# A change to a kernel

A Trainium2 kernel in Tile for eight cores. Each change is traced through the code before it is run; then its result is given, and at the end why.

## The inputs

From the reference program:

~~~python
kernel_name = 'mk_seq_postln_d2_jaxref_r8_8be355'
~~~

The reference program's inputs, by name, type and shape, before any split over the cores:

~~~text
L0_attn_x: bfloat16 [16, 256, 128]
L0_attn_Wqkv: bfloat16 [128, 384]
L0_attn_Wo: bfloat16 [128, 128]
L0_attn_bo: bfloat16 [128]
L0_ffn_router_weight: bfloat16 [128, 8]
L0_ffn_gate_up_proj: bfloat16 [8, 128, 256]
L0_ffn_gate_up_proj_bias: bfloat16 [8, 256]
L0_ffn_down_proj: bfloat16 [8, 128, 128]
L0_ffn_down_proj_bias: bfloat16 [8, 128]
L1_attn_Wq: bfloat16 [256, 128]
L1_attn_Wk: bfloat16 [256, 128]
L1_attn_Wv: bfloat16 [128, 128]
L1_attn_Wo: bfloat16 [128, 128]
L1_ffn_gate_w: bfloat16 [8, 128]
L1_ffn_ln_gamma: bfloat16 [128]
L1_ffn_ln_beta: bfloat16 [128]
L1_ffn_fc1s: bfloat16 [8, 512, 128]
L1_ffn_b1s: bfloat16 [8, 512]
L1_ffn_fc2s: bfloat16 [8, 128, 512]
L1_ffn_b2s: bfloat16 [8, 128]
~~~

## The kernel

This version passes the check below.

~~~python
import numpy as np
import ml_dtypes
from contextlib import ExitStack
from concourse import libnrt, mybir
from concourse import replica_groups as rgroups
F32 = mybir.dt.float32
BF16 = mybir.dt.bfloat16
F16 = mybir.dt.float16
AF = mybir.ActivationFunctionType
OP = mybir.AluOpType
AX = mybir.AxisListType
EN = mybir.EngineType
QK_LIM = 4.0
GROUPS = [list(range(8))]
NEG = -1.0e30
LN_EPS = 1e-5
K_TOP = 512
N_THR = 16
N_ITER = 6
def input_shard_spec():
    return {"L0_attn_x": (("core_a", "core_b", "hbm"), None, None)}
def _tables():
    p = np.arange(128)
    r = p % 32
    c = np.arange(32)
    zero = np.zeros((128, 32))
    one = np.ones((128, 32))
    full = np.full((128, 32), NEG)
    t0 = {"ident": np.eye(128)}
    t1 = {}
    t1["A32"] = (p[:, None] % 32 == p[None, :] % 32)
    t1["E32"] = (p[:, None] // 32 == p[None, :] // 32)
    tri_gt = (c[None, :] > r[:, None]) * NEG
    tri_lt = (c[None, :] < r[:, None]) * NEG
    t1["maskS"] = np.concatenate([tri_gt, full, zero, tri_gt], 1)
    t1["maskST"] = np.concatenate([tri_lt, zero, full, tri_lt], 1)
    t1["nid32"] = -(r[:, None] == c[None, :]).astype(np.float64)
    t1["ones"] = np.ones((128, 128))
    t2 = {}
    keep = (c[None, :] >= r[:, None]) * 1.0
    t2["mulST"] = np.concatenate([keep, one, zero, keep], 1)
    t2["tri"] = (p[:, None] <= p[None, :])
    sel = np.zeros((128, 8, 128))
    for e in range(8):
        sel[e, e, :] = 1.0
    t2["sel"] = sel.reshape(128, 1024)
    f0 = {}
    half = 4
    inv = 1.0 / 10000.0 ** (np.arange(half, dtype=np.float32) / half)
    t = np.arange(256, dtype=np.float32)
    fr = t[None, :] * inv[(p % 8) // 2][:, None].astype(np.float32)
    f0["cos"] = np.cos(fr)
    t0["sin"] = np.sin(fr)
    f0["hm8"] = (p[:, None] // 8 % 4 == np.arange(4)[None, :])
    f0["onesk"] = np.ones((128, 128))
    f1 = {}
    f1["identf"] = np.eye(128)
    f1["hm4"] = (p[:, None] // 16 % 4 == np.arange(4)[None, :])
    f1["ethr"] = (p[:, None] // 8 == np.arange(16)[None, :])
    f1["tcol"] = (p[:, None] // 8 + 1.0)
    rep = np.zeros((128, 128))
    for q in range(128):
        rep[q % 8, q] = 1.0
    f1["rep8"] = rep
    return t0, t1, t2, f0, f1
def to_physical(arm, logical):
    return libnrt.PhysicalAddress.from_phys(rgroups.logical_to_physical_core_id(logical, arm.node_id_4), node_id=arm.node_id_4)
def _pack(d):
    names, cols, off = {}, [], 0
    for k, v in d.items():
        v = np.asarray(v, dtype=np.float64)
        names[k] = (off, v.shape[1])
        cols.append(v)
        off += v.shape[1]
    return names, np.concatenate(cols, 1)
def kernel(tc, ins, outs):
    nc = tc.nc
    def AP(t):
        return t[tuple(slice(None) for _ in t.shape)]
    out = AP(outs[0])
    V, S, G, T, SY = nc.vector, nc.scalar, nc.gpsimd, nc.tensor, nc.sync
    with ExitStack() as es:
        cp = es.enter_context(tc.sbuf_pool(name="const", bufs=1))
        wp = es.enter_context(tc.sbuf_pool(name="work", bufs=2))
        pp = es.enter_context(tc.psum_pool(name="ps", bufs=1))
        _n = [0]
        def ct(shape, dt, name):
            return cp.tile(shape, dt, name=name, tag=name)
        stream = ["0"]
        def wt(shape, dt, tag, bufs=1):
            _n[0] += 1
            tag = tag + stream[0]
            return wp.tile(shape, dt, name=f"{tag}_{_n[0]}", tag=tag, bufs=bufs)
        def ps1(shape=(128, 512), dt=F32):
            _n[0] += 1
            tag = "pj" + stream[0]
            return pp.tile(list(shape), dt, name=f"{tag}_{_n[0]}", tag=tag, bufs=4)
        tabs = {}
        def load_tab(eng, d, dt, name):
            names, arr = _pack(d)
            dram = nc.inline_tensor(arr.astype(ml_dtypes.bfloat16 if dt == BF16 else np.float32), name=name + "_d")
            t_ = ct([128, arr.shape[1]], dt, name)
            eng.dma_start(out=t_[:], in_=dram[:, :])
            for k, (o, w) in names.items():
                tabs[k] = t_[:, o:o + w]
        t0, t1, t2, f0, f1 = _tables()
        def C(name):
            return tabs[name]
        gubz = ct([128, 2048], BF16, "gubz")
        b1z = ct([128, 4096], BF16, "b1z")
        seven_row = np.zeros((1, 2048))
        seven_row[0, 1::2] = 7.0
        seven_d = nc.inline_tensor(seven_row.astype(ml_dtypes.bfloat16), name="seven_d")
        P = [[ct([128, 2, 8, 256], BF16, f"P{b}{i}") for i in range(2)] for b in range(2)]
        vbd = [[ct([128, 8, 4, 36], BF16, f"vbd{l}{b}") for b in range(2)] for l in range(2)]
        vaug = [ct([128, 2, 4, 36], BF16, f"vaug{b}") for b in range(2)]
        qms = [ct([128, 4, 256], BF16, f"qm{b}") for b in range(2)]
        qms1 = [ct([128, 2, 2, 256], BF16, f"qm1{b}") for b in range(2)]
        for b in range(2):
            V.memset(qms[b][:], 0.0)
        for b in range(2):
            V.memset(vbd[0][b][:], 0.0)
            for h in range(4):
                V.memset(vbd[0][b][32 * h:32 * h + 32, :, :, 32 + h:33 + h], 1.0)
        for b in range(2):
            for t_ in P[b]:
                G.memset(t_[:, :, 2:4, 0:64], 0.0)
                G.memset(t_[:, :, 6:8, 128:192], 0.0)
        G.memset(gubz[:], 0.0)
        xt = ct([128, 4, 128], BF16, "xt")
        SY.dma_start(out=xt[:], in_=AP(ins["L0_attn_x"]).rearrange("b (h p) d -> p (b h) d", p=128))
        wqkv = ct([128, 384], BF16, "wqkv")
        S.dma_start(out=wqkv[:], in_=ins["L0_attn_Wqkv"][:, :])
        load_tab(SY, t0, BF16, "t0")
        load_tab(S, f0, F32, "f0")
        load_tab(SY, t1, BF16, "t1")
        wo = ct([128, 128], BF16, "wo")
        S.dma_start(out=wo[:], in_=ins["L0_attn_Wo"][:, :])
        bo = ct([1, 128], BF16, "bo")
        SY.dma_start(out=bo[:], in_=AP(ins["L0_attn_bo"]).unsqueeze(0))
        load_tab(SY, f1, F32, "f1")
        rw = ct([128, 8], BF16, "rw")
        SY.dma_start(out=rw[:], in_=ins["L0_ffn_router_weight"][:, :])
        SY.dma_start(out=gubz[32:33, :], in_=seven_d[:, :])
        SY.dma_start(out=gubz[0:1, :], in_=AP(ins["L0_ffn_gate_up_proj_bias"]).rearrange("e f -> (e f)").unsqueeze(0))
        gu = ct([128, 8, 256], BF16, "gu")
        SY.dma_start(out=gu[:], in_=AP(ins["L0_ffn_gate_up_proj"]).rearrange("e h f -> h e f"))
        load_tab(SY, t2, BF16, "t2")
        dn = ct([128, 8, 128], BF16, "dn")
        SY.dma_start(out=dn[:], in_=AP(ins["L0_ffn_down_proj"]).rearrange("e i h -> i e h"))
        dnb = ct([8, 128], BF16, "dnb")
        SY.dma_start(out=dnb[:], in_=ins["L0_ffn_down_proj_bias"][:, :])
        gw = ct([8, 128], BF16, "gw")
        SY.dma_start(out=gw[:], in_=ins["L1_ffn_gate_w"][:, :])
        b1 = ct([8, 512], BF16, "b1")
        SY.dma_start(out=b1[:], in_=ins["L1_ffn_b1s"][:, :])
        lng = ct([1, 2, 128], BF16, "lng")
        SY.dma_start(out=lng[:, 0, :], in_=AP(ins["L1_ffn_ln_gamma"]).unsqueeze(0))
        SY.dma_start(out=lng[:, 1, :], in_=AP(ins["L1_ffn_ln_beta"]).unsqueeze(0))
        wqT = ct([128, 1, 256], BF16, "wqT")
        wkT = ct([128, 1, 256], BF16, "wkT")
        wvT = ct([128, 1, 128], BF16, "wvT")
        woT = ct([128, 1, 128], BF16, "woT")
        f1T = ct([128, 1, 4096], BF16, "f1T")
        f2T = ct([128, 4, 1024], BF16, "f2T")
        for t_, n_ in ((wqT, "L1_attn_Wq"), (wkT, "L1_attn_Wk"), (wvT, "L1_attn_Wv"), (woT, "L1_attn_Wo")):
            SY.dma_start_transpose(out=t_[:], in_=ins[n_][:, :])
        SY.dma_start_transpose(out=f1T[:], in_=AP(ins["L1_ffn_fc1s"]).rearrange("n f d -> (n f) d"))
        SY.dma_start_transpose(out=f2T[:], in_=AP(ins["L1_ffn_fc2s"]).rearrange("n d f -> (n d) f"))
        b2bc = ct([128, 8, 128], BF16, "b2bc")
        SY.dma_start(out=b2bc[:], in_=AP(ins["L1_ffn_b2s"]).rearrange("e d -> (e d)").partition_broadcast(128).rearrange("p (e d) -> p e d", e=8))
        ident = C("ident")
        ones256 = C("ones")[:, 0:1].to_broadcast([128, 256])
        identf = C("identf")
        eps_half = ct([128, 2], F32, "eps_half")
        G.memset(eps_half[:], -0.5)
        def late_memsets():
            for b in range(2):
                G.memset(yslow[b][:], 0.0)
            for b in range(2):
                G.memset(qms1[b][:], 0.0)
                v_ = vbd[1][b]
                G.memset(v_[:], 0.0)
                for h in range(4):
                    G.memset(v_[32 * h:32 * h + 32, :, :, 32 + h:33 + h], 1.0)
                G.memset(vaug[b][:, :, :, 32:36], 1.0)
            G.memset(b1z[:], 0.0)
            SY.dma_start(out=b1z[0:1, :], in_=AP(ins["L1_ffn_b1s"]).rearrange("e f -> (e f)").unsqueeze(0))
        wrot = ct([128, 128, 2], BF16, "wrot")
        wq2 = wqkv[:, 0:256].rearrange("p (a b) -> p a b", b=2)
        V.tensor_scalar(out=wrot[:, :, 0], in0=wq2[:, :, 1], scalar1=-1.0, scalar2=None, op0=OP.mult)
        V.tensor_copy(out=wrot[:, :, 1], in_=wq2[:, :, 0])
        wrotf = wrot[:].rearrange("p a b -> p (a b)")
        def transpose2(src, dt, idn):
            pt_ = ps1((128, 256), dt)
            for i in range(2):
                T.transpose(out=pt_[:, 128 * i:128 * i + 128], in_=src[:, i, :], identity=idn)
            return pt_
        def ln(src, dst, want=False):
            mv = wt([128, 2, 2], F32, "mv", 4)
            for i in range(2):
                st6 = wt([128, 6], F32, "st6", 4)
                V.bn_stats(out=st6[:], in_=src[:, i, :])
                V.bn_aggr(out=mv[:, i, :], in_=st6[:])
            ve = wt([128, 2], F32, "ve")
            V.tensor_scalar(out=ve[:], in0=mv[:, :, 1], scalar1=LN_EPS, scalar2=None, op0=OP.add)
            rs = wt([128, 2], F32, "rs", 4)
            G.tensor_tensor(out=rs[:], in0=ve[:], in1=eps_half[:], op=OP.pow)
            for i in range(2):
                V.tensor_scalar(out=dst[:, i, :], in0=src[:, i, :], scalar1=mv[:, i, 0:1], scalar2=rs[:, i:i + 1],
                                op0=OP.subtract, op1=OP.mult)
            return mv, rs
        def make_vbd(dst, xT_, wv, on_act=2):
            xr = wt([128, 8, 4, 32], BF16, "xr")
            V.tensor_copy(out=xr[:], in_=xT_[:].rearrange("p (n r) -> p n r", r=32).unsqueeze(2).to_broadcast([128, 8, 4, 32]))
            for g in range(2):
                pv = ps1((128, 4, 128))
                for n in range(4):
                    T.matmul(out=pv[:, n, :], lhsT=xr[:, 4 * g + n, :, :].rearrange("p h r -> p (h r)"), rhs=wv, start=True, stop=True)
                for h in range(4):
                    r_ = slice(32 * h, 32 * h + 32)
                    o_ = dst[r_, 4 * g:4 * g + 4, :, 8 * h:8 * h + 8]
                    i_ = pv[r_, :, :].rearrange("p n (j c) -> p n j c", j=4)[:, :, :, 8 * h:8 * h + 8]
                    if h < on_act:
                        S.copy(out=o_, in_=i_)
                    else:
                        V.tensor_copy(out=o_, in_=i_)
        def pv_matmuls(jp, y, Pt, vb, va):
            for jj in range(2):
                j = 2 * jp + jj
                for hf in range(2):
                    nk = 4 * hf + 4
                    for kt in range(nk):
                        T.matmul(out=y[:, hf, j, :], lhsT=Pt[:, jj, kt, 128 * hf:128 * hf + 128],
                                 rhs=vb[:, kt, j, :], start=(kt == 0), stop=(kt == nk - 1 and va is None))
                    if va is not None:
                        if hf == 1:
                            T.matmul(out=y[:, hf, j, :], lhsT=C("ones"), rhs=va[:, 0, j, :], start=False, stop=False)
                        T.matmul(out=y[:, hf, j, :], lhsT=C("tri"), rhs=va[:, hf, j, :], start=False, stop=True)
        def normalise(y, den, dst):
            r = wt([128, 2, 4, 4], F32, "recip")
            V.reciprocal(out=r[:], in_=den)
            V.tensor_tensor(out=dst[:].rearrange("p f (j h d) -> p (f j) h d", j=4, h=4),
                            in0=y[:].rearrange("p f j c -> p (f j) c")[:, :, 0:32].rearrange("p g (h d) -> p g h d", h=4),
                            in1=r[:].rearrange("p f j h -> p (f j) h").unsqueeze(3).to_broadcast([128, 8, 4, 8]), op=OP.mult)
        scale = 8.0 ** -0.5
        last = {}
        x3Ts = {}
        xTs, x1, x2, x3, stat3, sc, kw, zT = {}, {}, {}, {}, {}, {}, {}, {}
        mine = ct([8, 513], F32, "mine")
        def stage_a():
            q0s, q1s, us, ws = {}, {}, {}, {}
            for b in range(2):
                stream[0] = str(b)
                xT = xTs[b] = ct([128, 256], BF16, f"xT{b}")
                pt = transpose2(xt[:, 2 * b:2 * b + 2, :], BF16, ident)
                if b == 0:
                    V.tensor_copy(out=xT[:], in_=pt[:])
                else:
                    S.copy(out=xT[:], in_=pt[:])
            for b in range(2):
                stream[0] = str(b)
                q1 = ps1((128, 2, 256))
                for c in range(2):
                    T.matmul(out=q1[:, c, :], lhsT=wrotf[:, 128 * c:128 * c + 128], rhs=xTs[b][:], start=True, stop=True)
                q1s[b] = wt([128, 2, 256], BF16, "wbs", 2)
                S.copy(out=q1s[b][:], in_=q1[:])
            for b in range(2):
                stream[0] = str(b)
                q0s[b] = ps1((128, 2, 256))
                for c in (1, 0):
                    T.matmul(out=q0s[b][:, c, :], lhsT=wqkv[:, 128 * c:128 * c + 128], rhs=xTs[b][:], start=True, stop=True)
            for b in range(2):
                V.tensor_reduce(out=qkmax[:, b:b + 1], in_=q1s[b][:].rearrange("p c t -> p (c t)"), axis=AX.X, op=OP.max, apply_absolute_value=True)
            guard()
            for b in range(2):
                stream[0] = str(b)
                us[b] = wt([128, 2, 256], BF16, "sl", 2)
                ws[b] = wt([128, 2, 256], BF16, "up", 2)
                kT = kTs[b] = ct([128, 256], BF16, f"kT{b}")
                V.tensor_tensor(out=us[b][:], in0=q0s[b][:], in1=C("cos").unsqueeze(1).to_broadcast([128, 2, 256]), op=OP.mult)
                V.tensor_tensor(out=ws[b][:], in0=q1s[b][:], in1=C("sin").unsqueeze(1).to_broadcast([128, 2, 256]), op=OP.mult)
                V.tensor_tensor(out=kT[:], in0=us[b][:, 1, :], in1=ws[b][:, 1, :], op=OP.add)
                for j in range(4):
                    r_ = slice(32 * j, 32 * j + 32)
                    V.tensor_tensor(out=qms[b][r_, j, :], in0=us[b][r_, 0, :], in1=ws[b][r_, 0, :], op=OP.add)
                kds[b] = make_bd(kT[:], "kd", V, V, S, S)
            for b in range(2):
                stream[0] = str(b)
                make_vbd(vbd[0][b], xTs[b], wqkv[:, 256:384], 3)
        def make_bd(src, tag, *engines):
            bd = wt([128, 8, 4, 32], BF16, tag)
            for h in range(4):
                eng = engines[h]
                o_ = bd[:, :, h, :]
                i_ = src.rearrange("p (n r) -> p n r", r=32)
                m_ = C("hm8")[:, h:h + 1]
                if eng is S:
                    S.activation(out=o_, in_=i_, func=AF.Copy, scale=m_)
                else:
                    eng.tensor_scalar(out=o_, in0=i_, scalar1=m_, scalar2=None, op0=OP.mult)
            return bd
        def row_max(b):
            qf = wt([128, 256], BF16, "x1T")
            km = wt([128, 4, 256], BF16, "km")
            V.memset(km[:], 0.0)
            for j in range(4):
                r_ = slice(32 * j, 32 * j + 32)
                V.tensor_copy(out=qf[r_, :], in_=qms[b][r_, j, :])
                V.tensor_copy(out=km[r_, j, :], in_=kTs[b][r_, :])
            bdq = make_bd(qf[:], "bdq", V, V, V, V)
            nms = []
            for jp in range(2):
                mx = wt([128, 2, 8], F32, "mx", 2)
                for p in range(4):
                    W = 64 * p + 64
                    for jj in range(2):
                        s = ps1((128, 512))
                        for a in range(2):
                            T.matmul(out=s[:, a * W:a * W + W], lhsT=bdq[:, 2 * p + a, :, :].rearrange("p h r -> p (h r)"),
                                     rhs=km[:, 2 * jp + jj, 0:W], start=(a == 0), stop=False)
                        T.matmul(out=s[:, 0:2 * W].rearrange("p (a w) -> p a w", a=2)[:, :, W - 64:W], lhsT=ident,
                                 rhs=C("maskS").rearrange("p (a w) -> p a w", a=2), start=False, stop=True)
                        V.tensor_reduce(out=mx[:, jj, 2 * p:2 * p + 2], in_=s[:, 0:2 * W].rearrange("p (a w) -> p a w", a=2),
                                        axis=AX.X, op=OP.max)
                nm = wt([128, 2, 8, 32], BF16, "nm", 2)
                nms.append(nm)
                V.tensor_tensor(out=nm[:].rearrange("p j n r -> p (j n) r"), in0=C("nid32").unsqueeze(1).to_broadcast([128, 16, 32]),
                                in1=mx[:].rearrange("p j n -> p (j n)").unsqueeze(2).to_broadcast([128, 16, 32]), op=OP.mult)
            return nms
        def softmax_attention(b, nms, dst):
            y = ps1((128, 2, 4, 36))
            for jp in range(2):
                Pt = P[b][jp]
                for p in range(4):
                    W = 256 - 64 * p
                    q_lo = 64 * p
                    for jj in range(2):
                        st = ps1((128, 512))
                        if nms is not None:
                            T.matmul(out=st[:, 0:2 * W], lhsT=C("E32"),
                                     rhs=nms[jp][:, jj, 2 * p:8, :].rearrange("p n r -> p (n r)").unsqueeze(1).to_broadcast([128, 2, W]), start=True, stop=False)
                        for a in range(2):
                            T.matmul(out=st[:, a * W:a * W + W], lhsT=kds[b][:, 2 * p + a, :, :].rearrange("p h r -> p (h r)"),
                                     rhs=qms[b][:, 2 * jp + jj, q_lo:256], start=(nms is None and a == 0), stop=False)
                        last["a_pe"] = T.matmul(out=st[:, 0:2 * W].rearrange("p (a w) -> p a w", a=2)[:, :, 0:64], lhsT=ident,
                                                rhs=C("maskST").rearrange("p (a w) -> p a w", a=2), start=False, stop=True)
                        last["a_act"] = S.activation(out=Pt[:, jj, 2 * p:2 * p + 2, q_lo:256], in_=st[:, 0:2 * W].rearrange("p (a w) -> p a w", a=2),
                                                     func=AF.Exp, scale=scale)
                pv_matmuls(jp, y, Pt, vbd[0][b], None)
            normalise(y, y[:, :, :, 32:36], dst)
        kTs, kds = {}, {}
        qkmax = ct([128, 2], F32, "qkmax")
        yslow = [ct([128, 2, 128], BF16, f"yslow{b}") for b in range(2)]
        unsafe = ct([128, 1], mybir.dt.uint8, "unsafe")
        uflag = ct([128, 1], mybir.dt.int32, "uflag")
        def guard():
            stream[0] = "0"
            ok = ct([128, 2], F32, "ok")
            V.tensor_scalar(out=ok[:], in0=qkmax[:], scalar1=QK_LIM, scalar2=None, op0=OP.is_le)
            pk = ps1((128, 2))
            T.matmul(out=pk[:], lhsT=C("onesk"), rhs=ok[:], start=True, stop=True)
            V.tensor_scalar(out=uflag[:], in0=pk[:, 0:1], scalar1=pk[:, 1:2], scalar2=255.5, op0=OP.add, op1=OP.is_lt)
        def fallback():
            flag = nc.values_load(uflag[0:1, 0:1], engines=(EN.PE, EN.Activation, EN.DVE))
            V.tensor_copy(out=unsafe[:], in_=uflag[:])
            with tc.If(flag != 0, preferred_fallthrough_block=False):
                for b in range(2):
                    stream[0] = str(b)
                    softmax_attention(b, row_max(b), yslow[b])
        def stage_a2(b):
            stream[0] = str(b)
            xT = xTs[b]
            y_sb = ct([128, 2, 128], BF16, f"y_sb{b}")
            softmax_attention(b, None, y_sb)
            V.copy_predicated(y_sb[:].rearrange("p i d -> p (i d)"), unsafe[:].to_broadcast([128, 256]), yslow[b][:].rearrange("p i d -> p (i d)"))
            ptb = transpose2(y_sb, BF16, ident)
            yT = wt([128, 256], BF16, "yT")
            S.copy(out=yT[:], in_=ptb[:])
            r0 = ps1((128, 2, 128))
            for i in range(2):
                T.matmul(out=r0[:, i, :], lhsT=xT[:, 128 * i:128 * i + 128], rhs=ident, start=True, stop=False)
                T.matmul(out=r0[:, i, :], lhsT=C("ones")[0:1, :], rhs=bo[:], start=False, stop=False)
                T.matmul(out=r0[:, i, :], lhsT=yT[:, 128 * i:128 * i + 128], rhs=wo[:], start=False, stop=True)
            x1[b] = ct([128, 2, 128], F32, f"x1{b}")
            ln(r0, x1[b])
        par = {}
        def params():
            rwf = par["rwf"] = ct([128, 8], F32, "rwf")
            G.tensor_copy(out=rwf[:], in_=rw[:])
            dnbs = par["dnbs"] = ct([8, 128], BF16, "dnbs")
            G.tensor_scalar(out=dnbs[:], in0=dnb[:], scalar1=1.702, scalar2=None, op0=OP.mult)
        def params2():
            pt = ps1((128, 512), BF16)
            for c in range(4):
                T.transpose(out=pt[:, 8 * c:8 * c + 8], in_=b1[:, 128 * c:128 * c + 128], identity=ident[0:8, 0:8])
            T.transpose(out=pt[:, 32:40], in_=gw[:], identity=ident[0:8, 0:8])
            for c in range(2):
                T.transpose(out=pt[:, 40 + 2 * c:41 + 2 * c], in_=lng[:, c, :], identity=ident[0:1, 0:1])
            allT = ct([128, 44], F32, "allT")
            V.tensor_copy(out=allT[:, 0:40], in_=pt[:, 0:40])
            par["b1T"] = allT[:, 0:32].rearrange("p (c e) -> p c e", c=4)
            V.tensor_copy(out=allT[:, 40:42], in_=pt[:, 40:44].rearrange("p (a b) -> p a b", b=2)[:, :, 0])
            par["gwT"] = allT[:, 32:40]
            par["lgT"] = allT[:, 40:42]
            gwsq = ct([8, 128], F32, "gwsq")
            G.tensor_tensor(out=gwsq[:], in0=gw[:], in1=gw[:], op=OP.mult)
            bsq = ct([8, 1], F32, "bsq")
            V.reduce_sum(out=bsq[:], in_=gwsq[:], axis=AX.X)
            V.tensor_scalar(out=bsq[:], in0=bsq[:], scalar1=130.0, scalar2=1e-30, op0=OP.mult, op1=OP.add)
            hp = ct([8, 1], F32, "hp")
            G.memset(hp[:], 0.5)
            G.tensor_tensor(out=mine[:, 512:513], in0=bsq[:], in1=hp[:], op=OP.pow)
        C7 = 7.0 * 1.702
        silu7 = float(C7 / (1.0 + np.exp(-C7)))
        def stage_c(b, after_pe, after_act):
            stream[0] = str(b)
            ptf = transpose2(x1[b], F32, identf)
            x1T = wt([128, 256], BF16, "x1T")
            x1Tf = wt([128, 256], F32, "x1Tf", 2)
            V.tensor_copy(out=x1Tf[:], in_=ptf[:])
            S.copy(out=x1T[:], in_=ptf[:])
            lg = ps1((128, 2, 8))
            for i in range(2):
                T.matmul(out=lg[:, i, :], lhsT=x1Tf[:, 128 * i:128 * i + 128], rhs=par["rwf"][:], start=True, stop=True)
            top = wt([128, 2, 8], F32, "top")
            for i in range(2):
                V.max(out=top[:, i, :], in_=lg[:, i, :])
            ms = wt([128, 2], F32, "ms")
            V.tensor_tensor(out=ms[:], in0=top[:, :, 0], in1=top[:, :, 1], op=OP.add)
            z = wt([128, 2, 8], F32, "zr")
            V.scalar_tensor_tensor(out=z[:], in0=ms[:].unsqueeze(2).to_broadcast([128, 2, 8]), scalar=-0.5, in1=lg[:], op0=OP.mult, op1=OP.add)
            sel2 = wt([128, 2, 8], F32, "sel2")
            V.tensor_tensor(out=sel2[:], in0=lg[:], in1=top[:, :, 1:2].to_broadcast([128, 2, 8]), op=OP.is_ge)
            th = wt([128, 2, 8], F32, "th")
            S.activation(out=th[:], in_=z[:], func=AF.Tanh)
            hw = wt([128, 2, 8], F32, "hw")
            V.tensor_scalar(out=hw[:], in0=th[:], scalar1=0.5 / 1.702, scalar2=0.5 / 1.702, op0=OP.mult, op1=OP.add)
            wrt = wt([128, 2, 8], BF16, "wrt")
            V.tensor_tensor(out=wrt[:], in0=hw[:], in1=sel2[:], op=OP.mult)
            pw = ps1((128, 256), BF16)
            for i in range(2):
                T.transpose(out=pw[0:8, 128 * i:128 * i + 128], in_=wrt[:, i, :], identity=ident)
            wT = wt([8, 256], BF16, "wT")
            V.tensor_copy(out=wT[:], in_=pw[0:8, :])
            acts = []
            for ep in range(4):
                sl = wt([128, 2, 256], BF16, "sl", 2)
                up = wt([128, 2, 256], BF16, "up", 2)
                with tc.issue_after(after_pe):
                    gs = []
                    for k in range(2):
                        g = ps1((128, 2, 256))
                        gs.append(g)
                        for ee in range(2):
                            e = 2 * ep + ee
                            T.matmul(out=g[:, ee, :], lhsT=gubz[:, 256 * e + k:256 * e + 256:2], rhs=ones256, start=True, stop=False)
                            last["c_pe"] = T.matmul(out=g[:, ee, :], lhsT=gu[:, e, k:256:2], rhs=x1T[:], start=False, stop=True)
                with tc.issue_after(after_act):
                    S.activation(out=sl[:], in_=gs[0][:], func=AF.Silu, scale=1.702)
                    last["c_act"] = S.activation(out=up[:], in_=gs[1][:], func=AF.Relu)
                wbp = ps1((128, 2, 256))
                for ee in range(2):
                    e = 2 * ep + ee
                    T.matmul(out=wbp[:, ee, :], lhsT=C("sel")[0:8, 128 * e:128 * e + 128], rhs=wT[:], start=True, stop=True)
                wbs = wt([128, 2, 256], BF16, "wbs", 2)
                S.copy(out=wbs[:], in_=wbp[:])
                V.tensor_scalar(out=up[:], in0=up[:], scalar1=14.0, scalar2=-6.0, op0=OP.min, op1=OP.add)
                V.scalar_tensor_tensor(out=sl[:], in0=sl[:], scalar=silu7, in1=up[:], op0=OP.min, op1=OP.mult)
                a2 = wt([128, 2, 256], BF16, "a2", 4)
                V.tensor_tensor(out=a2[:], in0=sl[:], in1=wbs[:], op=OP.mult)
                acts.append(a2)
            acc = ps1((128, 2, 128))
            for i in range(2):
                T.matmul(out=acc[:, i, :], lhsT=x1Tf[:, 128 * i:128 * i + 128], rhs=identf, start=True, stop=False)
                T.matmul(out=acc[:, i, :], lhsT=wT[:, 128 * i:128 * i + 128], rhs=par["dnbs"][:], start=False, stop=False)
                for e in range(8):
                    T.matmul(out=acc[:, i, :], lhsT=acts[e // 2][:, e % 2, 128 * i:128 * i + 128], rhs=dn[:, e, :], start=False, stop=(e == 7))
            x2[b] = ct([128, 2, 128], F32, f"x2{b}")
            ln(acc, x2[b])
        def stage_d(b):
            stream[0] = str(b)
            ptf = transpose2(x2[b], F32, identf)
            x2T = wt([128, 256], BF16, "x2T")
            S.copy(out=x2T[:], in_=ptf[:])
            x2Tf = wt([128, 256], F32, "x1Tf", 2)
            V.tensor_copy(out=x2Tf[:], in_=ptf[:])
            kT = wt([128, 2, 256], BF16, "kT1")
            for c, w_ in ((1, wkT), (0, wqT)):
                pq = ps1((128, 2, 256))
                for g in range(2):
                    T.matmul(out=pq[:, g, :], lhsT=w_[:, 0, 128 * g:128 * g + 128], rhs=x2T[:], start=True, stop=True)
                if c == 1:
                    S.copy(out=kT[:], in_=pq[:])
                else:
                    for jj in range(2):
                        r_ = slice(64 * jj, 64 * jj + 64)
                        S.activation(out=qms1[b][r_, jj, :, :], in_=pq[r_, :, :], func=AF.Copy, scale=0.25)
            kbd = wt([128, 2, 8, 4, 32], BF16, "kbd")
            for h in range(4):
                V.tensor_scalar(out=kbd[:, :, :, h, :], in0=kT[:].rearrange("p g (n r) -> p g n r", r=32),
                                scalar1=C("hm4")[:, h:h + 1], scalar2=None, op0=OP.mult)
            pv = ps1((128, 2, 128))
            for i in range(2):
                T.matmul(out=pv[:, i, :], lhsT=x2T[:, 128 * i:128 * i + 128], rhs=wvT[:, 0, :], start=True, stop=True)
            V.tensor_copy(out=vaug[b][:, :, :, 0:32], in_=pv[:].rearrange("p i (j c) -> p i j c", j=4))
            make_vbd(vbd[1][b], x2T, wvT[:, 0, :])
            y1_sb = ct([128, 2, 128], BF16, f"y1_sb{b}")
            y = ps1((128, 2, 4, 36))
            for jp in range(2):
                Pt = P[b][jp]
                for p in range(4):
                    W = 256 - 64 * p
                    q_lo = 64 * p
                    for jj in range(2):
                        st = ps1((128, 512))
                        for a in range(2):
                            T.matmul(out=st[:, a * W:a * W + W], lhsT=kbd[:, jp, 2 * p + a, :, :].rearrange("p h r -> p (h r)"),
                                     rhs=qms1[b][:, jj, jp, q_lo:256], start=True, stop=True)
                        S.activation(out=Pt[:, jj, 2 * p:2 * p + 2, q_lo:256], in_=st[:, 0:2 * W].rearrange("p (a w) -> p a w", a=2),
                                     func=AF.Square, bias=1.0)
                    V.tensor_tensor(out=Pt[:, :, 2 * p:2 * p + 2, q_lo:q_lo + 64], in0=Pt[:, :, 2 * p:2 * p + 2, q_lo:q_lo + 64],
                                    in1=C("mulST").rearrange("p (a w) -> p a w", a=2).unsqueeze(1).to_broadcast([128, 2, 2, 64]), op=OP.mult)
                pv_matmuls(jp, y, Pt, vbd[1][b], vaug[b])
            ye = wt([128, 2, 4, 4], F32, "ye")
            V.tensor_scalar(out=ye[:], in0=y[:, :, :, 32:36], scalar1=2e-12, scalar2=None, op0=OP.add)
            normalise(y, ye[:], y1_sb)
            ptb = transpose2(y1_sb, BF16, ident)
            y1T = wt([128, 256], BF16, "yT")
            S.copy(out=y1T[:], in_=ptb[:])
            pr = ps1((128, 2, 128))
            for i in range(2):
                T.matmul(out=pr[:, i, :], lhsT=x2Tf[:, 128 * i:128 * i + 128], rhs=identf, start=True, stop=False)
                T.matmul(out=pr[:, i, :], lhsT=y1T[:, 128 * i:128 * i + 128], rhs=woT[:, 0, :], start=False, stop=True)
            x3[b] = ct([128, 2, 128], F32, f"x3{b}")
            stat3[b] = ln(pr, x3[b])
            ptf = transpose2(x3[b], F32, identf)
            x3T = ct([128, 256], F32, f"x3T{b}")
            x3Ts[b] = x3T
            V.tensor_copy(out=x3T[:], in_=ptf[:])
            psc = ps1((128, 256))
            T.matmul(out=psc[0:8, :], lhsT=par["gwT"], rhs=x3T[:], start=True, stop=True)
            V.tensor_copy(out=mine[:, 256 * b:256 * b + 256], in_=psc[0:8, :])
        oe = ct([128, 4, 8, 128], BF16, "oe")
        zT = ct([128, 512], BF16, "zTall")
        def stage_e(b):
            stream[0] = str(b)
            pst = ps1((128, 2, 8))
            for i in range(2):
                T.transpose(out=pst[:, i, :], in_=mine[:, 256 * b + i:256 * b + 256:2], identity=identf[0:8, 0:8])
            sc[b] = ct([128, 2, 8], F32, f"sc{b}")
            V.tensor_copy(out=sc[b][:], in_=pst[:])
            mv, rs = stat3[b]
            v3 = wt([128, 2], F32, "v3")
            V.tensor_tensor(out=v3[:], in0=rs[:], in1=rs[:], op=OP.mult)
            V.tensor_tensor(out=v3[:], in0=v3[:], in1=mv[:, :, 1], op=OP.mult)
            V.tensor_scalar(out=v3[:], in0=v3[:], scalar1=LN_EPS, scalar2=None, op0=OP.add)
            rs2 = wt([128, 2], F32, "rs2")
            G.tensor_tensor(out=rs2[:], in0=v3[:], in1=eps_half[:], op=OP.pow)
            zz = wt([128, 2, 128], BF16, "zz")
            for i in range(2):
                V.tensor_scalar(out=zz[:, i, :], in0=x3[b][:, i, :], scalar1=rs2[:, i:i + 1], scalar2=None, op0=OP.mult)
            ptb = transpose2(zz, BF16, ident)
            V.tensor_scalar(out=zT[:, 256 * b:256 * b + 256], in0=ptb[:], scalar1=par["lgT"][:, 0:1], scalar2=par["lgT"][:, 1:2], op0=OP.mult, op1=OP.add)
        def stage_f(after_pe, after_act):
            pend = []
            def down(b, e, h):
                po = ps1((128, 2, 128))
                for i in range(2):
                    for c in range(4):
                        T.matmul(out=po[:, i, :], lhsT=h[:, c, i:256:2], rhs=f2T[:, c, 128 * e:128 * e + 128], start=(c == 0), stop=(c == 3))
                V.tensor_tensor(out=oe[:, 2 * b:2 * b + 2, e, :], in0=po[:], in1=b2bc[:, e, :].unsqueeze(1).to_broadcast([128, 2, 128]), op=OP.add)
            for b, e in [(b, e) for b in range(2) for e in range(8)]:
                zt = zT[:, 256 * b:256 * b + 256]
                h = wt([128, 4, 256], BF16, "h", 2)
                for c2 in range(2):
                    with tc.issue_after(after_pe):
                        ph = ps1((128, 2, 256))
                        for a in range(2):
                            o_ = 512 * e + 128 * (2 * c2 + a)
                            if b == 0:
                                T.matmul(out=ph[:, a, :], lhsT=b1z[:, o_:o_ + 128], rhs=ones256, start=True, stop=False)
                            T.matmul(out=ph[:, a, :], lhsT=f1T[:, 0, o_:o_ + 128], rhs=zt, start=(b == 1), stop=True)
                    with tc.issue_after(after_act):
                        if b == 0:
                            S.activation(out=h[:, 2 * c2:2 * c2 + 2, :], in_=ph[:], func=AF.Gelu_apprx_tanh)
                        else:
                            for a in range(2):
                                c = 2 * c2 + a
                                S.activation(out=h[:, c, :], in_=ph[:, a, :], func=AF.Gelu_apprx_tanh, bias=par["b1T"][:, c, e:e + 1])
                pend.append((b, e, h))
                if len(pend) > 1:
                    down(*pend.pop(0))
            down(*pend.pop(0))
            for b in range(2):
                kw[b] = ct([128, 2, 8], F32, f"kw{b}")
                with tc.issue_after(after_act):
                    S.activation(out=kw[b][:], in_=sc[b][:], func=AF.Tanh)
                V.tensor_scalar(out=kw[b][:], in0=kw[b][:], scalar1=0.5, scalar2=0.5, op0=OP.mult, op1=OP.add)
        stage_a()
        late_memsets()
        fallback()
        stage_a2(0)
        params()
        stage_a2(1)
        a_pe, a_act = last["a_pe"].ins, last["a_act"].ins
        stage_c(0, a_pe, a_act)
        params2()
        stage_d(0)
        stage_c(1, a_pe, a_act)
        stage_d(1)
        c_pe, c_act = last["c_pe"].ins, last["c_act"].ins
        stage_e(0)
        stage_e(1)
        ethr16 = ct([128, 16], F16, "ethr16")
        G.tensor_copy(out=ethr16[:], in_=C("ethr"))
        got = ct([8, 513], F32, "got")
        with tc.collective(replica_groups=GROUPS, shared_outs=[got[:]], sems=1) as cc:
            (recv,) = cc.sems
            inc = cc.remote_dma_broadcast_einops(got[:], mine[:], remote_sem=recv, rearrange="R S f -> S R f")
            cc.wait_inc(recv, inc, acquire=[got[:]])
        pg = ps1((128, 512))
        pg2 = ps1((128, 8))
        T.matmul(out=pg2[:, 0:1], lhsT=C("rep8")[0:8, :], rhs=got[:, 512:513], start=True, stop=True)
        T.matmul(out=pg[:], lhsT=C("rep8")[0:8, :], rhs=got[:, 0:512], start=True, stop=True)
        bnd = ct([128, 1], F32, "bnd")
        V.tensor_copy(out=bnd[:], in_=pg2[:, 0:1])
        step = ct([128, N_ITER], F32, "step")
        for it in range(N_ITER):
            V.tensor_scalar(out=step[:, it:it + 1], in0=bnd[:], scalar1=float(2.0 / (N_THR + 1) ** (it + 1)), scalar2=None, op0=OP.mult)
        cur = wt([128, 1], F32, "lo", 2)
        V.tensor_scalar(out=cur[:], in0=bnd[:], scalar1=-1.0, scalar2=None, op0=OP.mult)
        base = wt([128, 1], F32, "nb", 2)
        V.tensor_scalar(out=base[:], in0=C("tcol"), scalar1=step[:, 0:1], scalar2=cur[:], op0=OP.mult, op1=OP.add)
        adv = ct([128, 1], F32, "adv0")
        G.memset(adv[:], 0.0)
        for it in range(N_ITER):
            junk = wt([128, 512], BF16, "junk", 2)
            cnt = wt([128, 1], F16, "cnt", 2)
            V.scalar_tensor_tensor(out=junk[:], in0=pg[:], scalar=adv[:], in1=base[:].to_broadcast([128, 512]), op0=OP.subtract, op1=OP.is_ge, accum_out=cnt[:])
            if it > 0:
                cur2 = wt([128, 1], F32, "lo", 2)
                V.tensor_tensor(out=cur2[:], in0=cur[:], in1=adv[:], op=OP.add)
                cur = cur2
            if it + 1 < N_ITER:
                base = wt([128, 1], F32, "nb", 2)
                V.tensor_scalar(out=base[:], in0=C("tcol"), scalar1=step[:, it + 1:it + 2], scalar2=cur[:], op0=OP.mult, op1=OP.add)
            pc = ps1((128, 16))
            T.matmul(out=pc[:], lhsT=cnt[:].to_broadcast([128, 128]), rhs=ethr16[:], start=True, stop=True)
            jk = wt([128, 16], F32, "jk", 2)
            adv = wt([128, 1], F32, "nn", 2)
            V.scalar_tensor_tensor(out=jk[:], in0=pc[:], scalar=float(K_TOP) - 0.5, in1=step[:, it:it + 1].to_broadcast([128, 16]), op0=OP.is_ge, op1=OP.mult, accum_out=adv[:])
        cur2 = wt([128, 1], F32, "lo", 2)
        V.tensor_tensor(out=cur2[:], in0=cur[:], in1=adv[:], op=OP.add)
        cur = cur2
        allthr = ct([1, 8], F32, "allthr")
        with tc.collective(replica_groups=GROUPS, shared_outs=[allthr[:]], sems=1) as cc:
            (recv,) = cc.sems
            inc = cc.remote_dma_broadcast_einops(allthr[:], cur[0:1, :], remote_sem=recv, repeat="R p f -> S p (R f)")
            cc.wait_inc(recv, inc, acquire=[allthr[:]])
        pth = ps1((128, 8))
        T.matmul(out=pth[:], lhsT=C("onesk")[0:1, :], rhs=allthr[:], start=True, stop=True)
        pths = ct([128, 8], F32, "pths")
        V.tensor_copy(out=pths[:], in_=pth[:])
        stream[0] = "0"
        stage_f(c_pe, c_act)
        x4s = [ct([128, 2, 128], BF16, f"x4{b}") for b in range(2)]
        identf2 = ct([128, 128], F32, "identf2")
        G.tensor_scalar(out=identf2[:], in0=identf, scalar1=2.0, scalar2=None, op0=OP.mult)
        for b in range(2):
            stream[0] = str(b)
            kmask = wt([128, 2, 8], F32, "kmask")
            V.tensor_tensor(out=kmask[:], in0=sc[b][:], in1=pths[:].unsqueeze(1).to_broadcast([128, 2, 8]), op=OP.is_ge)
            wk = wt([128, 2, 8], F32, "wk")
            V.tensor_tensor(out=wk[:], in0=kmask[:], in1=kw[b][:], op=OP.mult)
            pf = ps1((128, 2, 128))
            for i in range(2):
                T.matmul(out=pf[:, i, :], lhsT=x3Ts[b][:, i:256:2], rhs=identf2[:], start=True, stop=False)
                for e in range(8):
                    dg = wt([128, 128], BF16, "dg", 4)
                    if e % 3 == 2:
                        S.activation(out=dg[:], in_=ident, func=AF.Copy, scale=wk[:, i, e:e + 1])
                    else:
                        V.tensor_scalar(out=dg[:], in0=ident, scalar1=wk[:, i, e:e + 1], scalar2=None, op0=OP.mult)
                    T.matmul(out=pf[:, i, :], lhsT=dg[:], rhs=oe[:, 2 * b + i, e, :], start=False, stop=(e == 7))
            ln(pf, x4s[b])
        every = [ct([128, 8, 256], BF16, f"every{b}") for b in range(2)]
        ov = out.rearrange("(r b) (p i) d -> p b r (i d)", r=8, p=128)
        for b in range(2):
            G.memset(every[b][:], 0.0)
        with tc.collective(replica_groups=GROUPS, shared_outs=[every[0][:], every[1][:]], sems=2) as cc:
            for arm in tc.SwitchCoreId([EN.Pool], n=128):
                rank = arm.logical % 8
                root = to_physical(arm, arm.logical - rank)
                if rank == 0:
                    cc.wait_entry_barrier(synchronizes=[])
                    for b in range(2):
                        inc = 0
                        for r_ in range(1, 8):
                            src = to_physical(arm, arm.logical + r_)
                            inc += bin(rgroups.get_dma_mask_from_physical(src.phys, root.phys)).count("1")
                        cc.wait_inc(cc.sems[b], inc, acquire=[every[b][:]])
                else:
                    for b in range(2):
                        cc.remote_dma(every[b][:, rank, :], x4s[b][:].rearrange("p i d -> p (i d)"), remote_sem=cc.sems[b], pid=root.pnc, routing_id=root.rid,
                                      dma_engine_mask=rgroups.get_dma_mask_from_physical(arm.pa.phys, root.phys))
        for b in range(2):
            (SY if b == 0 else S).dma_start(out=ov[:, b, 0, :], in_=x4s[b][:].rearrange("p i d -> p (i d)"))
            (SY if b == 0 else S).dma_start(out=ov[:, b, 1:8, :], in_=every[b][:, 1:8, :])
~~~

## The check

Each version is built for the chip and then run in the instruction-level simulator with its race detector on. The run must end, and the outputs must be finite and agree with the reference within bounds. A version can fail by a data race, a semaphore race, a deadlock, NaN or inf, wrong values, a read of memory that it has not written, or a refusal by the build. The simulator fills memory that was never written with NaN and refuses most reads of bytes that still belong to an earlier tile. Tile gives a tile its slot at its first write; tiles of one tag take their slots in the order in which the code first writes them, while other ready work may be reordered; a deadlock over slots is found when the kernel is built.

## Change 1, to the kernel above

~~~diff
--- before.py
+++ after.py
@@ -172,8 +172,6 @@
         ident = C("ident")
         ones256 = C("ones")[:, 0:1].to_broadcast([128, 256])
         identf = C("identf")
-        eps_half = ct([128, 2], F32, "eps_half")
-        G.memset(eps_half[:], -0.5)
         def late_memsets():
             for b in range(2):
                 G.memset(yslow[b][:], 0.0)
@@ -202,10 +200,8 @@
                 st6 = wt([128, 6], F32, "st6", 4)
                 V.bn_stats(out=st6[:], in_=src[:, i, :])
                 V.bn_aggr(out=mv[:, i, :], in_=st6[:])
-            ve = wt([128, 2], F32, "ve")
-            V.tensor_scalar(out=ve[:], in0=mv[:, :, 1], scalar1=LN_EPS, scalar2=None, op0=OP.add)
             rs = wt([128, 2], F32, "rs", 4)
-            G.tensor_tensor(out=rs[:], in0=ve[:], in1=eps_half[:], op=OP.pow)
+            G.tensor_scalar(out=rs[:], in0=mv[:, :, 1], scalar1=LN_EPS, scalar2=-0.5, op0=OP.add, op1=OP.pow)
             for i in range(2):
                 V.tensor_scalar(out=dst[:, i, :], in0=src[:, i, :], scalar1=mv[:, i, 0:1], scalar2=rs[:, i:i + 1],
                                 op0=OP.subtract, op1=OP.mult)
@@ -387,9 +383,9 @@
         par = {}
         def params():
             rwf = par["rwf"] = ct([128, 8], F32, "rwf")
-            G.tensor_copy(out=rwf[:], in_=rw[:])
+            V.tensor_copy(out=rwf[:], in_=rw[:])
             dnbs = par["dnbs"] = ct([8, 128], BF16, "dnbs")
-            G.tensor_scalar(out=dnbs[:], in0=dnb[:], scalar1=1.702, scalar2=None, op0=OP.mult)
+            V.tensor_scalar(out=dnbs[:], in0=dnb[:], scalar1=1.702, scalar2=None, op0=OP.mult)
         def params2():
             pt = ps1((128, 512), BF16)
             for c in range(4):
@@ -404,13 +400,11 @@
             par["gwT"] = allT[:, 32:40]
             par["lgT"] = allT[:, 40:42]
             gwsq = ct([8, 128], F32, "gwsq")
-            G.tensor_tensor(out=gwsq[:], in0=gw[:], in1=gw[:], op=OP.mult)
+            V.tensor_tensor(out=gwsq[:], in0=gw[:], in1=gw[:], op=OP.mult)
             bsq = ct([8, 1], F32, "bsq")
             V.reduce_sum(out=bsq[:], in_=gwsq[:], axis=AX.X)
             V.tensor_scalar(out=bsq[:], in0=bsq[:], scalar1=130.0, scalar2=1e-30, op0=OP.mult, op1=OP.add)
-            hp = ct([8, 1], F32, "hp")
-            G.memset(hp[:], 0.5)
-            G.tensor_tensor(out=mine[:, 512:513], in0=bsq[:], in1=hp[:], op=OP.pow)
+            G.tensor_scalar(out=mine[:, 512:513], in0=bsq[:], scalar1=0.5, scalar2=None, op0=OP.pow)
         C7 = 7.0 * 1.702
         silu7 = float(C7 / (1.0 + np.exp(-C7)))
         def stage_c(b, after_pe, after_act):
@@ -554,9 +548,8 @@
             v3 = wt([128, 2], F32, "v3")
             V.tensor_tensor(out=v3[:], in0=rs[:], in1=rs[:], op=OP.mult)
             V.tensor_tensor(out=v3[:], in0=v3[:], in1=mv[:, :, 1], op=OP.mult)
-            V.tensor_scalar(out=v3[:], in0=v3[:], scalar1=LN_EPS, scalar2=None, op0=OP.add)
             rs2 = wt([128, 2], F32, "rs2")
-            G.tensor_tensor(out=rs2[:], in0=v3[:], in1=eps_half[:], op=OP.pow)
+            G.tensor_scalar(out=rs2[:], in0=v3[:], scalar1=LN_EPS, scalar2=-0.5, op0=OP.add, op1=OP.pow)
             zz = wt([128, 2, 128], BF16, "zz")
             for i in range(2):
                 V.tensor_scalar(out=zz[:, i, :], in0=x3[b][:, i, :], scalar1=rs2[:, i:i + 1], scalar2=None, op0=OP.mult)
@@ -613,7 +606,7 @@
         stage_e(0)
         stage_e(1)
         ethr16 = ct([128, 16], F16, "ethr16")
-        G.tensor_copy(out=ethr16[:], in_=C("ethr"))
+        V.tensor_copy(out=ethr16[:], in_=C("ethr"))
         got = ct([8, 513], F32, "got")
         with tc.collective(replica_groups=GROUPS, shared_outs=[got[:]], sems=1) as cc:
             (recv,) = cc.sems
@@ -633,7 +626,7 @@
         base = wt([128, 1], F32, "nb", 2)
         V.tensor_scalar(out=base[:], in0=C("tcol"), scalar1=step[:, 0:1], scalar2=cur[:], op0=OP.mult, op1=OP.add)
         adv = ct([128, 1], F32, "adv0")
-        G.memset(adv[:], 0.0)
+        V.memset(adv[:], 0.0)
         for it in range(N_ITER):
             junk = wt([128, 512], BF16, "junk", 2)
             cnt = wt([128, 1], F16, "cnt", 2)
@@ -666,7 +659,7 @@
         stage_f(c_pe, c_act)
         x4s = [ct([128, 2, 128], BF16, f"x4{b}") for b in range(2)]
         identf2 = ct([128, 128], F32, "identf2")
-        G.tensor_scalar(out=identf2[:], in0=identf, scalar1=2.0, scalar2=None, op0=OP.mult)
+        V.tensor_scalar(out=identf2[:], in0=identf, scalar1=2.0, scalar2=None, op0=OP.mult)
         for b in range(2):
             stream[0] = str(b)
             kmask = wt([128, 2, 8], F32, "kmask")
@@ -687,7 +680,7 @@
         every = [ct([128, 8, 256], BF16, f"every{b}") for b in range(2)]
         ov = out.rearrange("(r b) (p i) d -> p b r (i d)", r=8, p=128)
         for b in range(2):
-            G.memset(every[b][:], 0.0)
+            V.memset(every[b][:], 0.0)
         with tc.collective(replica_groups=GROUPS, shared_outs=[every[0][:], every[1][:]], sems=2) as cc:
             for arm in tc.SwitchCoreId([EN.Pool], n=128):
                 rank = arm.logical % 8
~~~

### Trace

1. Hunks in the diff's order:
   - Head of kernel: `eps_half` ([128,2] F32, const tag) and its `G.memset` go.
   - `ln`: tile `ve` and its V add go. `rs` is now `G.tensor_scalar(in0=mv[:, :, 1], scalar1=LN_EPS, scalar2=-0.5, add, pow)`.
   - `params`: `rwf` and `dnbs` move from G to V.
   - `params2`: `gwsq` moves to V. `hp` goes, and `mine[:, 512:513]` becomes a G `tensor_scalar` with pow 0.5.
   - `stage_e`: the V in-place add on `v3` goes. `rs2` is one G op with add, then pow.
   - Main body: `ethr16`, the first `adv`, `identf2` and the two `every` memsets move to V.
   - No PSUM tile, pool count or explicit semaphore is altered.

2. Names. `eps_half` was read in `ln` and in `stage_e`, and both reads are replaced. `hp` was read only by the `mine` pow line, which is replaced. `ve` was read only by the old pow. No remaining line names any of the three, so no Python name is left dangling. Space shrinks: `eps_half` and small tiles for the rest go, so no sum is needed.

3. `ln` arithmetic. Before: ve = var + 1e-5 and rs = ve ** -0.5. After: op0 add with scalar1 gives var + 1e-5, and op1 pow with scalar2 gives the power -0.5. The operand order is the same as in the passing `hw` line, `scalar1=..., scalar2=..., op0=OP.mult, op1=OP.add`, where op0 uses scalar1 first. Is the base and exponent order right? The old tensor_tensor pow took in0 as base and in1 as exponent; the new form takes the stream as base and the scalar as exponent. The result is rsqrt(var + eps), as before.

4. `ln` shapes and memory. `mv` is [128,2,2] F32, so `mv[:, :, 1]` is [128,2] with a step of 2 elements (8 bytes). `rs` is [128,2]. Both lie in SBUF: `wt` uses `wp`, an sbuf pool. The Trainium skill's PSUM page bars GpSimd from PSUM. Does any new G operand touch it? The PSUM source `src` is read only by V's `bn_stats` and V's normalise, so no.

5. `ln` dependencies. `mv` is written twice by `V.bn_aggr(out=mv[:, i, :])`, for i=0 and i=1. Pool now reads both variance columns directly instead of V's `ve`. Could Pool read before i=1 lands? Both are tile accesses, and Tile records the read after write across engines and emits the wait. The V consumer of `rs` waits on Pool as before.

6. Slot life of `mv` and `rs`. Each stream calls `ln` in a2, c, d and the final loop: four tiles for `bufs=4`. `stat3[b]` holds the third pair until `stage_e`. The fourth call takes the fourth slot, so neither tile is recycled under the new Pool read. The lifetime of `mv` ends at a later or equal point, with no pressure added. Closed.

7. Is pow legal in a Pool tensor_scalar? The old code ran pow on G through tensor_tensor, and G already ran `tensor_scalar` with mult for `dnbs` and `identf2`. The combination is new in this code, and the Trainium skill does not give an operator table for it. Nothing printed forbids it: the tensors are F32, the immediates plain floats. Keeping these operations on G, while almost everything else moves to V, fits pow being available there. This stays a small residual risk of refusal.

8. `params`. `rw` ([128,8] BF16) and `dnb` ([8,128] BF16) are DMA loads issued at the top. V reads them and writes `rwf` F32 and `dnbs` BF16, neither an accumulation. Readers are the `lg` and `acc` matmuls, through `par`. The writers still precede those reads in tracing order, since `params()` comes before `stage_c(0, ...)`.

9. `params2`. `gwsq` on V takes `gw[:]` for both inputs, so both start at partition 0. The quadrant hang of the Trainium skill's VectorE page needs two inputs starting in different quadrants, so it does not apply. The next V instruction, `reduce_sum`, reads `gwsq` just written by V. That page warns that V's drain does not make a same-engine read safe, but Tile generates all semaphores, this pair included.

10. `mine[:, 512:513]`. Old: bsq ** 0.5 with a memset exponent. New: `scalar1=0.5, scalar2=None, op0=OP.pow`, the same value on 8 partitions. `bsq` is at least 1e-30 by the preceding V line, so no NaN arises. The other columns, 0:256 and 256:512, are written by V in `stage_d(0)` and `stage_d(1)`. Thus all 513 columns are written before the broadcast reads `mine[:]`.

11. `stage_e`. v3 = rs*rs*var by two V ops; then G computes (v3 + 1e-5) ** -0.5 into `rs2`. The removed add is exactly op0. `v3` is [128,2] dense F32, and one G read replaces one G read. Same value.

12. `ethr16`, `adv`, `identf2`. `ethr16` converts 0/1 from F32 to F16, exact, on V. `adv` ([128,1]) gets 0.0 from V before the first `scalar_tensor_tensor` reads it as its scalar, and Tile orders that pair. Trip 0 subtracts 0; trips 1 to 5 use the `nn` tiles, untouched. `identf2` is 2*I in F32, read by the final matmuls after its V write. All are unchanged in value.

13. The `every` memsets carry the ordering question. Before, Pool wrote zeros and Pool also ran the collective arms (`tc.SwitchCoreId([EN.Pool], n=128)`). Now V writes them. On rank 0, peers 1 to 7 write `every[b][:, rank, :]`. Could a remote write land before V's zeros, or race with them? The collective names `shared_outs=[every[0][:], every[1][:]]`, so both are declared to Tile before peers may write. A declared output after a V write is a write-after-write that Tile tracks per tile, whichever engine wrote first. Thus the readiness given to peers should wait for V.

14. Does `cc.wait_entry_barrier(synchronizes=[])` weaken that? It is the root's wait on other cores, and its empty list concerns what that wait synchronises locally; it does not remove the tile from `shared_outs`. The same collective already depends on V: `x4s[b]` is written by V in `ln` and read by `cc.remote_dma` on Pool, so V-to-Pool edges into the arms exist. The lowering of the ready signal is not printed, so some doubt remains.

15. On ranks 1 to 7, `every[b][:, 1:8, :]` is read by the final DMA and holds only zeros. Those bytes are still written, now by V; the DMA waits on the tile's writer. No unwritten read. On rank 0, `acquire=[every[b][:]]` orders the DMA after all arrivals.

16. Cycles. The V memsets have no inputs and no slot contention: `every0` and `every1` are separate const tags. The other moved V ops need only loads or earlier V and G results. Nothing waits on a collective that waits on it, so no cycle is formed.

17. Weighing. Values are identical in each hunk, all names resolve, and PSUM is untouched by G. The riskiest access is V's `every` memset against remote writes, closed by `shared_outs=[every[0][:], every[1][:]]`. The next risk is the pow operator in Pool's tensor_scalar, where nothing printed refuses it. The forecast is a pass.

Verdict before the run: it passes the check (chance of passing: 84 in 100).

### Result

The version was refused by the build.

~~~text
AssertionError: tensor_scalar on nc.gpsimd: op0=add and op1=pow must each be one of bypass, add, subtract, mult, max, min, is_equal, is_gt, is_ge, is_le, is_lt, the Pool engine's TENSOR_SCALAR op set (neuron-cc: NCC_IXCG966 "Instruction engine check failed (Pool)"; a bit-vector op pair is a Vector-engine-only form there, NCC_IBIR766). not_equal and the bit-vector ops run on nc.vector.tensor_scalar; divide, pow, mod and abs_max on neither engine's tensor_scalar
~~~

## Trying a fix

The build refuses a Pool `tensor_scalar` with op0=add and op1=pow: that engine's set runs from bypass to is_lt and has no pow. The first such line traced is `rs` in `ln`; step 7 saw the risk but let it pass. Two more lines carry the slip: `rs2` in `stage_e` (add, pow) and `mine[:, 512:513]` in `params2` (op0=pow). The message says that pow runs on neither engine's `tensor_scalar`, so moving these lines to V would be refused too. The repair can supply the exponent as a tensor, because `G.tensor_tensor` with OP.pow built in the passing kernel. So `eps_half` and `hp` return, filled by V to keep the move off Pool, and the two LN_EPS adds run on V before each pow. The other moves to V stay.

~~~diff
--- before.py
+++ after.py
@@ -173,4 +173,6 @@
         ones256 = C("ones")[:, 0:1].to_broadcast([128, 256])
         identf = C("identf")
+        eps_half = ct([128, 2], F32, "eps_half")
+        V.memset(eps_half[:], -0.5)
         def late_memsets():
             for b in range(2):
@@ -202,5 +204,7 @@
                 V.bn_aggr(out=mv[:, i, :], in_=st6[:])
             rs = wt([128, 2], F32, "rs", 4)
-            G.tensor_scalar(out=rs[:], in0=mv[:, :, 1], scalar1=LN_EPS, scalar2=-0.5, op0=OP.add, op1=OP.pow)
+            ve = wt([128, 2], F32, "ve")
+            V.tensor_scalar(out=ve[:], in0=mv[:, :, 1], scalar1=LN_EPS, scalar2=None, op0=OP.add)
+            G.tensor_tensor(out=rs[:], in0=ve[:], in1=eps_half[:], op=OP.pow)
             for i in range(2):
                 V.tensor_scalar(out=dst[:, i, :], in0=src[:, i, :], scalar1=mv[:, i, 0:1], scalar2=rs[:, i:i + 1],
@@ -405,5 +409,7 @@
             V.reduce_sum(out=bsq[:], in_=gwsq[:], axis=AX.X)
             V.tensor_scalar(out=bsq[:], in0=bsq[:], scalar1=130.0, scalar2=1e-30, op0=OP.mult, op1=OP.add)
-            G.tensor_scalar(out=mine[:, 512:513], in0=bsq[:], scalar1=0.5, scalar2=None, op0=OP.pow)
+            hp = ct([8, 1], F32, "hp")
+            V.memset(hp[:], 0.5)
+            G.tensor_tensor(out=mine[:, 512:513], in0=bsq[:], in1=hp[:], op=OP.pow)
         C7 = 7.0 * 1.702
         silu7 = float(C7 / (1.0 + np.exp(-C7)))
@@ -550,5 +556,6 @@
             V.tensor_tensor(out=v3[:], in0=v3[:], in1=mv[:, :, 1], op=OP.mult)
             rs2 = wt([128, 2], F32, "rs2")
-            G.tensor_scalar(out=rs2[:], in0=v3[:], scalar1=LN_EPS, scalar2=-0.5, op0=OP.add, op1=OP.pow)
+            V.tensor_scalar(out=v3[:], in0=v3[:], scalar1=LN_EPS, scalar2=None, op0=OP.add)
+            G.tensor_tensor(out=rs2[:], in0=v3[:], in1=eps_half[:], op=OP.pow)
             zz = wt([128, 2, 128], BF16, "zz")
             for i in range(2):
~~~

No `tensor_scalar` with pow is left, and the three `tensor_tensor` pow lines have the operands of the passing kernel. The restored tiles `eps_half`, `ve` and `hp` take only the space they had there. V now fills both exponents, and Tile makes Pool wait for those writes. What the refusal may have hidden is the move of the `every` memsets to V before remote writes; `shared_outs` names both tiles, so a pass is likely. Chance of passing: 88 in 100.

The patched version passed the check.

The run confirms that the patch cures the refusal; the patched version was not run on a chip. It gives up the fused add and pow and the removal of `eps_half`, `ve` and `hp`. "before each pow" is too wide: `LN_EPS` is added before two of the three, while `bsq` gets 1e-30. The adds could instead stay on Pool, with add as op0 and no op1. No run tested V's `every` memsets alone.

## Why change 1 failed

What decides the case is the operator set of one instruction form on one engine, and the rule comes from the builder's message. Before the change these lines were protected because Pool ran the power as `G.tensor_tensor(..., op=OP.pow)` with a tile as exponent, a form that the first kernel built.

On a chip. The build refuses this version, so no program exists and nothing reaches a chip.

The trace in hindsight. Step 7 was wrong where it took the absence of a printed rule for permission: "Nothing printed forbids it". It also inferred from pow staying on G that the operator was available there; that shows only the engine, not the instruction form. Its premise that "almost everything else moves to V" is too wide as well: the memsets of `P` and `gubz` and those in `late_memsets` stay on Pool.

The printed code offered a hint: every pow took its exponent from a tile filled with a constant, `G.memset(eps_half[:], -0.5)` or `G.memset(hp[:], 0.5)`, where an immediate would have been simpler. That is a warning, not proof.

Step 17 repeated step 7's answer, "nothing printed refuses it", and so its forecast of a pass was wrong. It also ranked the `every` memsets as riskier; the patched version leaves them on V and passed. Steps 3, 10 and 11 have the arithmetic right, but the build stopped before it could matter. Step 6 counts four `ln` calls per stream, which is right.

To carry over. When a change moves an operator from one instruction form to another, check that operator against the set of the new form on its engine. By the message, pow runs on neither engine's `tensor_scalar`, so a constant tile used as an exponent may be there because the scalar form does not take pow.
